# A change to a kernel

A Trainium2 kernel in raw Bass. Each change is traced through the code before it is run; then its result is given, and at the end why.

## The inputs

The reference program's inputs, by name, type and shape:

~~~text
x: float32 [128, 128, 128]
adj: float32 [128, 128, 128]
L0_gnn_Wq: float32 [128, 128]
L0_gnn_bq: float32 [128]
L0_gnn_Wk: float32 [128, 128]
L0_gnn_bk: float32 [128]
L0_gnn_Wv: float32 [128, 128]
L0_gnn_bv: float32 [128]
L0_gnn_Wo: float32 [128, 128]
L0_gnn_bo: float32 [128]
L0_ffn_Wr: float32 [128, 8]
L0_ffn_W1s: float32 [128, 512]
L0_ffn_b1s: float32 [512]
L0_ffn_W2s: float32 [512, 128]
L0_ffn_b2s: float32 [128]
L0_ffn_W1p: float32 [8, 128, 512]
L0_ffn_b1p: float32 [8, 512]
L0_ffn_W2p: float32 [8, 512, 128]
L0_ffn_b2p: float32 [8, 128]
~~~

## The kernel

This version passes the check below. Parts that the changes do not touch are left out, as marked.

~~~python
from contextlib import ExitStack
import concourse.bass as bass
from concourse import mybir
ALU = mybir.AluOpType
ACT = mybir.ActivationFunctionType
AX_X = mybir.AxisListType.X
F32 = mybir.dt.float32
U32 = mybir.dt.uint32
I32 = mybir.dt.int32
F16 = mybir.dt.float16
BF16 = mybir.dt.bfloat16
P = 128
NT = 128
GT = 4
NG = NT // GT
H = 8
HD = 16
VW = 2 * HD
HH = H // 2
NEG = -9000000000000000.0
EPS = 1e-5
E = 8
EA = E + 1
FC = 4
F = FC * P
TOP = 2
SHARED = E
UT = GT * P
WHOLE = TOP * NT * P // UT - E
HALF = UT // 2
NU = WHOLE + (TOP * NT * P - WHOLE * UT) // HALF + E
ROW = P + 2
REGION = NT * P + UT
assert REGION % P == 0 and (E - 1) * REGION // P + NT <= 2048
BLANK = E * REGION
SENT = NG - 5
KEPT = SENT + 2
SCALE_COLS = (NT + 1) * E
XS = 64.0
WS = 64.0
HS = 16.0
def attention_phase(nc, ctx, d, x_res, x_rows, row_words, logits, rt, row_sent, xT_dram, slots_dram):
    def sb(name, shape, dt=F32):
        return ctx.enter_context(nc.sbuf_tensor(name, shape, dt))
    def ps(name, shape, dt=F32):
        return ctx.enter_context(nc.psum_tensor(name, shape, dt))
    def sem(name):
        return ctx.enter_context(nc.semaphore(name))
# ... lines 49 to 52 left out
    wq, wk, wv, wo = (sb(n, [P, P]) for n in ("wq", "wk", "wv", "wo"))
    wr = sb("wr", [P, E])
    wr64 = sb("wr64", [P, E])
    wr16 = sb("wr16", [P, 2, E], F16)
    cols = sb("cols", [P, 3])
    parity = sb("parity", [P, 2])
    eq = sb("eq", [P, GT, E])
    key = sb("key", [P, GT])
    pick = rt.pick
    count = pick[:, :, GT]
    qb = sb("qb", [P, 1])
    kb = sb("kb", [P, 2])
    bv_mat = sb("bv_mat", [P, P])
    bo_rows = sb("bo_rows", [P, P])
    out_bias = sb("out_bias", [P, P])
    adj = sb("adj", [P, 2, GT, P])
    negmask = sb("negmask", [P, 2, GT, P], BF16)
    xn = sb("xn", [P, GT, P])
    xnT = sb("xnT", [P, GT * P])
    QT = sb("QT", [P, 2, GT * P])
    KT = sb("KT", [P, 2, 2, GT * P])
    V = sb("V", [P, 2, GT, H, VW])
    probs = sb("probs", [P, 2, H, P])
    pT = sb("pT", [P, 2, H, P])
    oT = sb("oT", [P, 2, P])
    attn = sb("attn", [P, 2, GT, H, HD])
    attnT = sb("attnT", [P, GT * P])
    xc2 = sb("xc2", [P, GT, P])
    x16 = sb("x16", [P, GT, 2, P], F16)
    xT = sb("xT", [P, 2, 2, GT * P], F16)
    bn1 = sb("bn1", [P, GT, 6])
    mv1 = sb("mv1", [P, 2, GT, 2])
    rs1 = sb("rs1", [P, 2, GT])
    bn2 = sb("bn2", [P, GT, 6])
    mv2 = sb("mv2", [P, GT, 2])
    ve1 = sb("ve1", [P, GT])
    ve2 = sb("ve2", [P, GT])
    half = sb("half", [P, GT])
    rs2s = sb("rs2s", [P, GT])
    smax = sb("smax", [P, H])
    turn = sb("turn_dve", [P, 1])
    rden = sb("rden", [P, H])
    S = ps("S", [P, 4, 512])
    PT = ps("PT", [P, HH, P])
    OD = ps("OD", [P, 512])
    ON = ps("ON", [P, 512])
    M0 = ps("M0", [P, 512])
    M16 = M0[:, :].bitcast(F16).rearrange("p (a t) -> p a t", a=2)
    S_heads = S[:, :, 0:2 * P].rearrange("p r (e k) -> p r e k", e=2)
    RANK = ON[:, H * VW:H * VW + GT * E].rearrange("p (j e) -> p j e", e=E)
    ON_heads = ON[:, 0:H * VW].rearrange("p (h c) -> p h c", h=H)
    consts = sem("consts")
    prep = sem("prep")
    bias_ps = sem("bias_ps")
    x_loaded = [sem("x_loaded0"), sem("x_loaded1")]
    adj_loaded = [sem("adj_loaded0"), sem("adj_loaded1")]
    names = ["bn1_done", "aggr1", "xn_ready", "mask_ready", "bias_added", "xT_ps", "xT_sb", "q_ps", "q_sb",
             "k_ps", "k_sb", "v_ps", "v_sb", "aT_ps", "aT_sb", "out_ps", "x2_done", "bn2_done", "aggr2", "rs1_done", "rs2_done", "ve1_done", "ve2_done", "rows_kept", "xc1_done", "xc2_done",
             "xs2_done", "hi_done", "split_done", "x2T_ps", "x2T_sb", "lg_ps", "lg_sb",
             "top_done", "eq_done", "keyed", "key_done", "pick_done", "rest_done", "rank_ps", "counted", "slot_terms", "slot_ready",
             "s_ps", "max_done", "sub_done", "exp_done", "pt_ps", "pt_sb", "pv_ps", "o_sb", "on_ps", "rec_done", "norm_done"]
    s = {n: sem(n) for n in names}
    def wait(eng, name, count):
        if not (isinstance(count, int) and count <= 0):
            eng.wait_ge(s[name], count)
    def set_up(eng, g):
        if not isinstance(g, int):
            eng.wait_ge(prep, 4)
    def has(g, off=0, n=NG):
        return not isinstance(g, int) or 0 <= g - off < n
    M0_ORDER = [("aT", 2, "aT_sb"), ("lg", 4, "lg_sb"), ("out", 2, "x2_done"), ("xT", -1, "xT_sb"),
                ("Q", -1, "q_sb"), ("K", -1, "k_sb"), ("V", -1, "v_sb"), ("x2T", 3, "x2T_sb")]
    def m0_free(pe, task, g):
        at = [t[0] for t in M0_ORDER].index(task)
        while True:
            at -= 1
            if at < 0:
                at, g = len(M0_ORDER) - 1, g - 1
                if isinstance(g, int) and g < -1:
                    return
            _, off, emptied = M0_ORDER[at]
            if has(g, off):
                wait(pe, emptied, g - off + 1)
                return
    ids_set = sem("ids_set")
    scan_steps = sem("scan_steps")
    xT_stored = [sem("xT_stored0"), sem("xT_stored1")]
    NCONST = 13
    distance = probs[:, :, :, :].rearrange("p b h k -> p (b h k)").bitcast(I32)[:, 0:SCALE_COLS]
    phase = pT[:, :, :, :].rearrange("p b h k -> p (b h k)").bitcast(I32)[:, 0:SCALE_COLS]
    nc_block = ctx.enter_context(nc.Block())
    @nc_block.sync
    def _(sp):
        for dst, src in ((ident[:], d["ident"]), (parity[:], d["parity"]), (wq[:], d["Wq"]), (wk[:], d["Wk"]),
                         (wv[:], d["Wv"]), (wo[:], d["Wo"]), (wr[:], d["Wr"]),
                         (cols[:, 0:1], d["bq"].unsqueeze(1)), (cols[:, 1:2], d["bk"].unsqueeze(1)),
                         (cols[:, 2:3], d["bv"].unsqueeze(1)),
                         (bo_rows[:], d["bo"].unsqueeze(0).to_broadcast([P, P])),
                         (rt.keys[:], d["rank_key"].unsqueeze(0).to_broadcast([P, E])),
                         (xc2[:, 0], d["before"])):
            sp.dma_start(dst, src).then_inc(consts, 16)
        def load_x(g, q):
            if not isinstance(g, int) or g >= 2:
                sp.wait_ge(x_loaded[q], g // 2 * 16 if isinstance(g, int) else (g - q) * 8)
            sp.dma_start(x_res[:, bass.ds(g * GT, GT), :],
                         d["x"][bass.ds(g * GT, GT)].rearrange("b t c -> t b c")).then_inc(x_loaded[q], 16)
        def load_adj(g, q):
            wait(sp, "mask_ready", g - 1)
            sp.dma_start(adj[:, q], d["adj"][bass.ds(g * GT, GT)].rearrange("b t c -> t b c")).then_inc(adj_loaded[q], 16)
        def store_xT(g, q):
            wait(sp, "x2T_sb", g + 1)
            sp.dma_start(xT_dram[bass.ds(g, 1)].rearrange("o p a t -> p o a t"),
                         xT[:, q].unsqueeze(1)).then_inc(xT_stored[q], 16)
        def keep_rows(g):
            wait(sp, "split_done", g + 1)
            sp.dma_start(x_rows[:, bass.ds(g * GT, GT), 0:2 * P], x16[:].rearrange("p j a c -> p j (a c)"))\
                .then_inc(s["rows_kept"], 16)
        load_x(0, 0)
        load_adj(0, 0)
# ... lines 172 to 194 left out
        for g in range(NG - 6, NG):
            store_xT(g, g % 2)
            if g + 1 < NG:
                keep_rows(g + 1)
        sp.wait_ge(s["rows_kept"], 16 * NG)
        sp.wait_ge(xT_stored[0], 16 * NG // 2)
        sp.wait_ge(xT_stored[1], 16 * NG // 2)
# ... lines 202 to 216 left out
    def _(pool):
# ... lines 218 to 224 left out
        def norm1(g, q):
            wait(pool, "aggr1", g + 1)
            wait(pool, "xT_ps", g)
            pool.tensor_scalar(ve1[:], mv1[:, q, :, 1], EPS, None, ALU.add).then_inc(s["ve1_done"], 1)
            wait(pool, "ve1_done", g + 1)
            pool.tensor_tensor(rs1[:, q], ve1[:], half[:], ALU.pow).then_inc(s["rs1_done"], 1)
            xg = x_res[:, bass.ds(g * GT, GT), :]
            pool.wait_ge(s["rs1_done"], 1)
            pool.tensor_tensor(xn[:], xg, mv1[:, q, :, 0:1].to_broadcast([P, GT, P]),
                               ALU.subtract).then_inc(s["xc1_done"], 1)
            wait(pool, "rs1_done", g + 1)
            wait(pool, "xc1_done", g + 1)
            pool.tensor_tensor(xn[:], xn[:], rs1[:, q].unsqueeze(2).to_broadcast([P, GT, P]),
                               ALU.mult).then_inc(s["xn_ready"], 1)
            set_up(pool, g)
            wait(pool, "xn_ready", g + 1)
# ... lines 241 to 244 left out
        def split(g):
            wait(pool, "aggr2", g + 1)
            wait(pool, "split_done", g)
            pool.tensor_scalar(ve2[:], mv2[:, :, 1], EPS, 1.0 / (XS * XS), ALU.add, ALU.mult).then_inc(s["ve2_done"], 1)
            wait(pool, "ve2_done", g + 1)
            pool.tensor_tensor(rs2s[:], ve2[:], half[:], ALU.pow).then_inc(s["rs2_done"], 1)
            pool.tensor_tensor(xc2[:], x_res[:, bass.ds(g * GT, GT), :], mv2[:, :, 0:1].to_broadcast([P, GT, P]),
                               ALU.subtract).then_inc(s["xc2_done"], 1)
            wait(pool, "rs2_done", g + 1)
            wait(pool, "xc2_done", g + 1)
            pool.tensor_tensor(xc2[:], xc2[:], rs2s[:].unsqueeze(2).to_broadcast([P, GT, P]),
                               ALU.mult).then_inc(s["xs2_done"], 1)
            set_up(pool, g)
            wait(pool, "x2T_ps", g)
            wait(pool, "rows_kept", 16 * g)
            wait(pool, "xs2_done", g + 1)
            pool.tensor_copy(x16[:, :, 0], xc2[:]).then_inc(s["hi_done"], 1)
            wait(pool, "hi_done", g + 1)
            pool.tensor_tensor(x16[:, :, 1], xc2[:], x16[:, :, 0], ALU.subtract).then_inc(s["split_done"], 1)
        def mask(g, q):
            pool.wait_ge(adj_loaded[q], (g // 2 + 1) * 16)
            wait(pool, "s_ps", (g - 1) * GT)
            pool.tensor_scalar(negmask[:, q], adj[:, q], 0.0, NEG, ALU.is_le, ALU.mult).then_inc(s["mask_ready"], 1)
        def scatter(g, j, paced=None):
            if paced is not None and paced < NT:
                wait(pool, "s_ps", paced + 1)
            wait(pool, "slot_ready", g + 1)
            wait(pool, "rows_kept", 16 * (g + 1))
            if g:
                pool.wait_ge(row_sent[j], 16 * g)
            pool.indirect_dma_start(slots_dram, bass.IndirectOffsetOnAxis(ap=rt.pair_slot[:, g * GT + j, 0:1], axis=0),
                                    row_words[:, g * GT + j, :], None).then_inc(row_sent[j], 16)
# ... lines 277 to 281 left out
        for g in range(NG + 3):
            late = has(g, 5) and g < NG
            if late:
                scatter(g - 5, 0, g * GT)
            if has(g, -1):
                mask(g + 1, (g + 1) % 2)
            if late:
                scatter(g - 5, 1, g * GT + 1)
            if has(g, -2):
                norm1(g + 2, g % 2)
            if late:
                scatter(g - 5, 2)
            if has(g, 2):
                split(g - 2)
            if late:
                scatter(g - 5, 3)
    @nc_block.vector
    def _(dve):
        dve.wait_ge(consts, 16 * NCONST)
        dve.wait_ge(prep, 4)
        dve.tensor_scalar(wr64[:], wr[:], WS, None, ALU.mult).then_inc(prep, 1)
        dve.tensor_scalar(bv_mat[:], ones[:], cols[:, 2:3], None, ALU.mult).then_inc(prep, 1)
        dve.tensor_scalar(qb[:], cols[:, 0:1], 0.25, None, ALU.mult).then_inc(prep, 1)
        dve.tensor_scalar(kb[:], parity[:], cols[:, 1:2], None, ALU.mult).then_inc(prep, 1)
        dve.wait_ge(prep, 8)
        dve.tensor_copy(wr16[:, 0], wr64[:]).then_inc(prep, 1)
        dve.wait_ge(prep, 9)
        dve.tensor_tensor(wr16[:, 1], wr64[:], wr16[:, 0], ALU.subtract).then_inc(prep, 1)
        dve.wait_ge(ids_set, 1)
        dve.tensor_scalar(phase, distance, E - 1, None, ALU.bitwise_and).then_inc(scan_steps, 1)
        dve.wait_ge(scan_steps, 1)
        dve.tensor_scalar(rt.later[:], phase, 0.0, None, ALU.is_equal).then_inc(scan_steps, 1)
        dve.wait_ge(scan_steps, 2)
        dve.scalar_tensor_tensor(out=rt.later[:], in0=distance, scalar=float(E), in1=rt.later[:],
                                 op0=ALU.is_ge, op1=ALU.mult).then_inc(scan_steps, 1)
        dve.tensor_copy(rt.before[:], xc2[:, 0]).then_inc(scan_steps, 1)
        dve.memset(rt.ones[:], 1.0).then_inc(scan_steps, 1)
        dve.tensor_scalar(rt.base[:], rt.keys[:], -float(REGION), float(E * REGION), ALU.mult, ALU.add).then_inc(scan_steps, 1)
        dve.wait_ge(scan_steps, 6)
        dve.tensor_scalar(count[:, 0], rt.base[:], 1.0 / P, None, ALU.mult).then_inc(s["counted"], 1)
        dve.wait_ge(bias_ps, 1)
        dve.tensor_tensor(out_bias[:], M0[:, 0:P], bo_rows[:], ALU.add).then_inc(prep, 1)
        def stats1(g, q):
            set_up(dve, g)
            dve.wait_ge(x_loaded[q], (g // 2 + 1) * 16 if isinstance(g, int) else (g - q) * 8 + 16)
            wait(dve, "xn_ready", g - 1)
            wait(dve, "aggr1", g)
            for j in range(GT):
                last = dve.bn_stats(bn1[:, j, :], x_res[:, g * GT + j, :])
            last.then_inc(s["bn1_done"], 1)
        def gather1(g, q):
            wait(dve, "bn1_done", g + 1)
            if not isinstance(g, int):
                dve.memset(turn[:], 0.0)
            for j in range(GT):
                last = dve.bn_aggr(mv1[:, q, j, :], bn1[:, j, :])
            last.then_inc(s["aggr1"], 1)
        def residual(g):
            wait(dve, "out_ps", g + 1)
            wait(dve, "bias_added", g + 1)
            xg = x_res[:, bass.ds(g * GT, GT), :]
            dve.tensor_tensor(xg, M0[:, :].rearrange("p (j c) -> p j c", j=GT), xg, ALU.add).then_inc(s["x2_done"], 1)
        def stats2(g):
            set_up(dve, g)
            wait(dve, "x2_done", g + 1)
            wait(dve, "aggr2", g)
            for j in range(GT):
                last = dve.bn_stats(bn2[:, j, :], x_res[:, g * GT + j, :])
            last.then_inc(s["bn2_done"], 1)
        def gather2(g):
            set_up(dve, g)
            wait(dve, "bn2_done", g + 1)
            wait(dve, "xs2_done", g)
            for j in range(GT):
                last = dve.bn_aggr(mv2[:, j, :], bn2[:, j, :])
            last.then_inc(s["aggr2"], 1)
        def normalise(t, g, q, j):
            wait(dve, "on_ps", t + 1)
            wait(dve, "norm_done", t)
            dve.reciprocal(rden[:], ON_heads[:, :, HD]).then_inc(s["rec_done"], 1)
            wait(dve, "rec_done", t + 1)
            if j == 0:
                wait(dve, "aT_ps", g - 1)
            dve.tensor_tensor(attn[:, q, j], ON_heads[:, :, 0:HD], rden[:].unsqueeze(2).to_broadcast([P, H, HD]),
                              ALU.mult).then_inc(s["norm_done"], 1)
        def softmax_shift(t, b):
            wait(dve, "s_ps", t + 1)
            wait(dve, "sub_done", t)
            dve.tensor_reduce(smax[:].rearrange("p (r e) -> p r e", e=2), S_heads, AX_X, ALU.max).then_inc(s["max_done"], 1)
            wait(dve, "max_done", t + 1)
            wait(dve, "pt_ps", 2 * (t - 1))
            dve.tensor_tensor(probs[:, b].rearrange("p (r e) k -> p r e k", e=2), S_heads,
                              smax[:].rearrange("p (r e) -> p r e", e=2).unsqueeze(3).to_broadcast([P, 4, 2, P]),
                              ALU.subtract).then_inc(s["sub_done"], 1)
        def choose(g, q):
            set_up(dve, g)
            lg = logits[:, bass.ds(g * GT, GT), :]
            top = rt.top1[:, bass.ds(g * GT, GT)]
            keys = rt.keys[:].unsqueeze(1).to_broadcast([P, GT, E])
            wait(dve, "lg_sb", g + 1)
            dve.tensor_reduce(top, lg, AX_X, ALU.max).then_inc(s["top_done"], 1)
            set_up(dve, g)
            wait(dve, "top_done", g + 1)
            dve.tensor_tensor(eq[:], lg, top.unsqueeze(2).to_broadcast([P, GT, E]), ALU.is_equal).then_inc(s["eq_done"], 1)
            wait(dve, "eq_done", g + 1)
            dve.tensor_tensor(eq[:], eq[:], keys, ALU.mult).then_inc(s["keyed"], 1)
            wait(dve, "keyed", g + 1)
            dve.tensor_reduce(key[:], eq[:], AX_X, ALU.max).then_inc(s["key_done"], 1)
            wait(dve, "key_done", g + 1)
            dve.tensor_tensor(pick[:, q, 0:GT], key[:].unsqueeze(2).to_broadcast([P, GT, E]), keys,
                              ALU.is_equal).then_inc(s["pick_done"], 1)
            set_up(dve, g)
            wait(dve, "pick_done", g + 1)
            dve.scalar_tensor_tensor(out=lg, in0=pick[:, q, 0:GT], scalar=-3.0e38, in1=lg,
                                     op0=ALU.mult, op1=ALU.add).then_inc(s["rest_done"], 1)
        def place(g, q, turned):
            wait(dve, "rank_ps", g + 1)
            wait(dve, "on_ps", turned)
            dve.tensor_tensor(eq[:], RANK, pick[:, q, 0:GT], ALU.mult).then_inc(s["slot_terms"], 1)
            with nc.allow_low_precision(reason="whole numbers up to 2048"):
                dve.tensor_reduce(count[:, 1 - q], pick[:, q].rearrange("p j e -> p e j"), AX_X, ALU.add).then_inc(s["counted"], 1)
            set_up(dve, g)
            wait(dve, "slot_terms", g + 1)
            with nc.allow_low_precision(reason="whole numbers below 2 ** 24"):
                dve.tensor_reduce(rt.pair_slot[:, bass.ds(g * GT, GT), 0], eq[:], AX_X, ALU.add).then_inc(s["slot_ready"], 1)
        def step(g, q):
            if isinstance(g, int) and g == -1:
                stats1(0, 0)
                gather1(0, 0)
                stats1(1, 1)
                gather1(1, 1)
                return
            for j in range(GT):
                t = g * GT + j
                if j == 0 and has(g, -2):
                    stats1(g + 2, q)
                if j == 2 and has(g, 2):
                    stats2(g - 2)
                if has(t, 0, NT):
                    softmax_shift(t, j % 2)
                if j == 1 and has(g, 2):
                    residual(g - 2)
                if j == 3 and has(g, 4):
                    place(g - 4, q, min(t - 2, NT) if isinstance(t, int) else t - 2)
                if has(t, 3, NT):
                    normalise(t - 3, g if j == 3 else g - 1, q if j == 3 else 1 - q, (j - 3) % GT)
                if j == 1 and has(g, 4):
                    choose(g - 4, q)
                if j == 0 and has(g, -2):
                    gather1(g + 2, q)
                if j == 2 and has(g, 2):
                    gather2(g - 2)
        pair_blocks(dve, step)
        choose(NG - 1, (NG - 1) % 2)
        place(NG - 1, (NG - 1) % 2, NT)
    @nc_block.scalar
    def _(act):
        act.wait_ge(prep, 8)
        def evac(task, g, q):
            if task == "xT":
                wait(act, "xT_ps", g + 1)
                act.activation(xnT[:], M0[:, :], ACT.Copy).then_inc(s["xT_sb"], 1)
            elif task == "Q":
                wait(act, "q_ps", g + 1)
                act.activation(QT[:, q], M0[:, :], ACT.Identity, bias=qb[:], scale=0.25).then_inc(s["q_sb"], 1)
            elif task == "K":
                wait(act, "k_ps", g + 1)
                act.activation(KT[:, q, 0], M0[:, :], ACT.Identity, bias=kb[:, 0:1], scale=parity[:, 0:1])
                act.activation(KT[:, q, 1], M0[:, :], ACT.Identity, bias=kb[:, 1:2],
                               scale=parity[:, 1:2]).then_inc(s["k_sb"], 1)
            elif task == "V":
                wait(act, "v_ps", g + 1)
                act.activation(V[:, q, :, :, 0:HD].rearrange("p j h c -> p (j h) c"),
                               M0[:, :].rearrange("p (j c) -> p j c", c=HD), ACT.Copy).then_inc(s["v_sb"], 1)
            elif task == "aT":
                wait(act, "aT_ps", g + 1)
                act.activation(attnT[:], M0[:, :], ACT.Copy).then_inc(s["aT_sb"], 1)
            elif task == "x2T":
                wait(act, "x2T_ps", g + 1)
                if not isinstance(g, int) or g >= 2:
                    act.wait_ge(xT_stored[q], g * 8 if q == 0 else (g - 1) * 8)
                act.activation(xT[:, q], M16, ACT.Copy).then_inc(s["x2T_sb"], 1)
            elif task == "lg":
                set_up(act, g)
                wait(act, "lg_ps", g + 1)
                act.activation(logits[:, bass.ds(g * GT, GT), :], M0[:, 0:GT * E].rearrange("p (j e) -> p j e", e=E),
                               ACT.Copy, scale=1.0 / (XS * WS)).then_inc(s["lg_sb"], 1)
        def keep_transposed(t, half):
            wait(act, "pt_ps", 2 * t + half + 1)
            if half == 0:
                wait(act, "pv_ps", t - 1)
            return PT[:, :, :]
        def step(g, q):
            for j in range(GT):
                t = g * GT + j
                b = {0: ("x2T", g - 4, q), 1: ("lg", g - 4, q), 2: ("xT", g + 1, 1 - q), 3: ("K", g + 1, 1 - q)}[j]
                a = {0: ("aT", g - 2, q), 1: None, 2: ("Q", g + 1, 1 - q), 3: ("V", g + 1, 1 - q)}[j]
                if has(b[1]):
                    evac(*b)
                if has(t, 1, NT):
                    act.activation(pT[:, (j - 1) % 2, 0:HH], keep_transposed(t - 1, 0), ACT.Copy).then_inc(s["pt_sb"], 1)
                if a and has(a[1]):
                    evac(*a)
                if has(t, 1, NT):
                    act.activation(pT[:, (j - 1) % 2, HH:H], keep_transposed(t - 1, 1), ACT.Copy).then_inc(s["pt_sb"], 1)
                if has(t, 0, NT):
                    wait(act, "sub_done", t + 1)
                    pr = probs[:, j % 2]
                    act.activation(pr, pr, ACT.Exp).then_inc(s["exp_done"], 1)
                if has(t, 2, NT):
                    wait(act, "pv_ps", t - 1)
                    act.activation(oT[:], OD[:, 0:2 * P].rearrange("p (a t) -> p a t", a=2), ACT.Copy).then_inc(s["o_sb"], 1)
        pair_blocks(act, step)
        evac("x2T", NG - 1, (NG - 1) % 2)
        evac("lg", NG - 1, (NG - 1) % 2)
    @nc_block.tensor
    def _(pe):
        pe.wait_ge(prep, 8)
        pe.matmul(M0[:, 0:P], bv_mat[:], wo[:], start=True, stop=True).then_inc(bias_ps, 1)
        pe.wait_ge(prep, 11)
        def m0_task(task, g, q, step_g):
            if task == "xT":
                wait(pe, "xn_ready", g + 1)
                m0_free(pe, task, step_g)
                for j in range(GT):
                    mm = pe.transpose(M0[:, j * P:(j + 1) * P], xn[:, j], ident[:])
                mm.then_inc(s["xT_ps"], 1)
            elif task in "QK":
                m0_free(pe, task, step_g)
                mm = pe.matmul(M0[:, :], (wq if task == "Q" else wk)[:], xnT[:], start=True, stop=True)
                mm.then_inc(s["q_ps" if task == "Q" else "k_ps"], 1)
            elif task == "V":
                m0_free(pe, task, step_g)
                for j in range(GT):
                    mm = pe.matmul(M0[:, j * P:(j + 1) * P], xnT[:, j * P:(j + 1) * P], wv[:], start=True, stop=True)
                mm.then_inc(s["v_ps"], 1)
            elif task == "aT":
                wait(pe, "norm_done", (g + 1) * GT)
                m0_free(pe, task, step_g)
                for j in range(GT):
                    mm = pe.transpose(M0[:, j * P:(j + 1) * P], attn[:, q, j].rearrange("p h c -> p (h c)"), ident[:])
                mm.then_inc(s["aT_ps"], 1)
            elif task == "out":
                wait(pe, "aT_sb", g + 1)
                m0_free(pe, task, step_g)
                for j in range(GT):
                    mm = pe.matmul(M0[:, j * P:(j + 1) * P], attnT[:, j * P:(j + 1) * P], wo[:], start=True, stop=True)
                mm.then_inc(s["out_ps"], 1)
            elif task == "x2T":
                wait(pe, "split_done", g + 1)
                m0_free(pe, task, step_g)
                for part in range(2):
                    for j in range(GT):
                        mm = pe.transpose(M16[:, part, j * P:(j + 1) * P], x16[:, j, part], ident16[:])
                mm.then_inc(s["x2T_ps"], 1)
            elif task == "lg":
                wait(pe, "x2T_sb", g + 1)
                m0_free(pe, task, step_g)
                for j in range(GT):
                    for n, (a, b) in enumerate(((0, 0), (0, 1), (1, 0))):
                        mm = pe.matmul(M0[:, j * E:(j + 1) * E], xT[:, q, a, j * P:(j + 1) * P],
                                       wr16[:, b], start=n == 0, stop=n == 2)
                mm.then_inc(s["lg_ps"], 1)
        def rank(g, q, tiles):
            wait(pe, "pick_done", g + 1)
            wait(pe, "counted", g + 1)
            wait(pe, "norm_done", tiles)
            pe.matmul(RANK, rt.before[:], pick[:, q, 0:GT], start=True, stop=False)
            pe.matmul(RANK, rt.ones[:], pick[:, q, GT].unsqueeze(1).to_broadcast([P, GT, E]), start=False, stop=False)
            for j in range(GT - 1):
                mm = pe.matmul(RANK[:, j + 1:GT], rt.ones[:], pick[:, q, j].unsqueeze(1).to_broadcast([P, GT - 1 - j, E]),
                               start=False, stop=j == GT - 2)
            mm.then_inc(s["rank_ps"], 1)
        def step(g, q):
            for j in range(GT):
                t = g * GT + j
                tasks = {0: (None, ("aT", g - 2, q), ("lg", g - 4, q)), 1: (None, ("out", g - 2, q), None),
                         2: (("xT", g + 1, 1 - q), ("Q", g + 1, 1 - q), ("K", g + 1, 1 - q)),
                         3: (None, ("V", g + 1, 1 - q), ("x2T", g - 3, 1 - q))}[j]
                if has(t, 0, NT):
                    if j == 0:
                        wait(pe, "k_sb", g + 1)
                        wait(pe, "mask_ready", g + 1)
                    wait(pe, "sub_done", t)
                    for r in range(4):
                        rows = slice(32 * r, 32 * r + 32)
                        pe.matmul(S_heads[:, r], QT[rows, q, j * P:(j + 1) * P], KT[rows, q, :, j * P:(j + 1) * P],
                                  start=True, stop=False)
                    for r in range(4):
                        mm = pe.matmul(S_heads[:, r], identb[:], negmask[:, q, j].unsqueeze(1).to_broadcast([P, 2, P]),
                                       start=False, stop=True)
                    mm.then_inc(s["s_ps"], 1)
                if j == 3 and has(g, 4):
                    rank(g - 4, q, min(t - 3, NT) if isinstance(t, int) else t - 3)
                if tasks[0] and has(tasks[0][1]):
                    m0_task(*tasks[0], g)
                if has(t, 1, NT):
                    wait(pe, "exp_done", t)
                    wait(pe, "pt_sb", 2 * (t - 1))
                    for h in range(HH):
                        mm = pe.transpose(PT[:, h], probs[:, (j - 1) % 2, h], ident[:])
                    mm.then_inc(s["pt_ps"], 1)
                if has(t, 3, NT):
                    wait(pe, "o_sb", t - 2)
                    wait(pe, "norm_done", t - 3)
                    for a in range(2):
                        mm = pe.transpose(ON[:, a * P:(a + 1) * P], oT[:, a], ident[:])
                    mm.then_inc(s["on_ps"], 1)
                if has(tasks[1][1]):
                    m0_task(*tasks[1], g)
                if has(t, 1, NT):
                    wait(pe, "pt_sb", 2 * (t - 1) + 1)
                    for h in range(HH):
                        mm = pe.transpose(PT[:, h], probs[:, (j - 1) % 2, HH + h], ident[:])
                    mm.then_inc(s["pt_ps"], 1)
                if has(t, 2, NT):
                    vq, vj = (q, j - 2) if j >= 2 else (1 - q, j + 2)
                    if vj == 0:
                        wait(pe, "v_sb", g + 1)
                    wait(pe, "pt_sb", 2 * (t - 1))
                    wait(pe, "o_sb", t - 2)
                    for a in range(2):
                        for r in range(HH):
                            mm = pe.matmul(OD[VW * r:VW * r + VW, a * P:(a + 1) * P], V[:, vq, vj, HH * a + r],
                                           pT[:, j % 2, HH * a + r], start=True, stop=True)
                    mm.then_inc(s["pv_ps"], 1)
                if tasks[2] and has(tasks[2][1]):
                    m0_task(*tasks[2], g)
        pair_blocks(pe, step)
        m0_task("lg", NG - 1, (NG - 1) % 2, NG + 3)
        rank(NG - 1, (NG - 1) % 2, NT)
def router_phase(nc, ctx, d, f, rt, logits, row_words, row_sent, xT_dram, slots_dram):
    def sb(name, shape, dt=F32):
        return ctx.enter_context(nc.sbuf_tensor(name, shape, dt))
    def sem(name):
        return ctx.enter_context(nc.semaphore(name))
    CH = 8
    CT = NT // CH
    eq = f.h16[:, 0, 0].rearrange("p c t -> p (c t)").bitcast(F32).rearrange("p (t e) -> p t e", e=E)
    pick2 = f.h16[:, 0, 1, 0:2].rearrange("p c t -> p (c t)").rearrange("p (t e) -> p t e", e=E)
# ... lines 622 to 624 left out
    NB = EA * FC + EA
    bias_rows = sb("bias_rows", [NB, P])
    R = f.Y[:, :].rearrange("p b j c -> p b (j c)")
# ... lines 628 to 641 left out
    def _(sp):
        sp.dma_start(f.hid[:, 0], d["W1s"]).then_inc(w_loaded[0], 16)
        sp.dma_start(f.hid[:, 1].rearrange("p (c d) -> p c d", c=FC),
                     d["W2s"].rearrange("(c p) d -> p c d", p=P)).then_inc(w_loaded[1], 16)
        sp.dma_start(f.ident[:], d["ident"]).then_inc(c_loaded, 16)
        sp.dma_start(bias_rows[0:E * FC], d["b1p"].rearrange("e (c p) -> (e c) p", p=P)).then_inc(c_loaded, 16)
        sp.dma_start(bias_rows[E * FC:EA * FC], d["b1s"].rearrange("(c p) -> c p", p=P)).then_inc(c_loaded, 16)
        sp.dma_start(bias_rows[EA * FC:EA * FC + E], d["b2p"]).then_inc(c_loaded, 16)
        sp.dma_start(bias_rows[EA * FC + E:NB], d["b2s"].unsqueeze(0)).then_inc(c_loaded, 16)
        for u in range(2):
            sp.dma_start(f.xT[:, u].unsqueeze(1), xT_dram[u:u + 1].rearrange("o p a t -> p o a t"))\
                .then_inc(f.xT_ready[u], 16)
    @block.scalar
    def _(act):
        for n, parts in enumerate(shared_parts):
            st = f.hid[:, n]
            act.wait_ge(w_loaded[n], 16)
            act.activation(st, st, ACT.Copy, scale=WS).then_inc(w_scaled, 1)
            act.wait_ge(w_scaled, n + 1)
            act.activation(parts[0], st, ACT.Copy).then_inc(w_hi, 1)
        act.wait_ge(biases_ps, 1)
        act.activation(f.biases[:], f.B6[:, 0:NB], ACT.Copy).then_inc(biases_sb, 1)
        act.wait_ge(diff_ready, 1)
        act.activation(rt.e2[:], diff[:], ACT.Exp).then_inc(exp2_ready, 1)
        act.wait_ge(exp2_ready, 1)
# ... lines 667 to 709 left out
    def _(dve):
        steps = [0]
        def then(ins):
            steps[0] += 1
            ins.then_inc(routed, 1)
            dve.wait_ge(routed, steps[0])
        def wide(v):
            return v.unsqueeze(2).to_broadcast([P, NT, E])
        def over_tiles(v):
            return v.unsqueeze(1).to_broadcast([P, NT, E])
# ... lines 720 to 722 left out
        then(dve.tensor_tensor(eq, logits[:], wide(m2[:]), ALU.is_equal))
        then(dve.tensor_tensor(eq, eq, keys, ALU.mult))
        then(dve.tensor_reduce(key[:], eq, AX_X, ALU.max))
        dve.tensor_tensor(pick2, wide(key[:]), keys, ALU.is_equal).then_inc(pick2_ready, 1)
        dve.wait_ge(counts_ps, 1)
        dve.tensor_copy(counts, chunk_counts.unsqueeze(2).to_broadcast([P, CH, P])).then_inc(counts_sb, 1)
        dve.wait_ge(ranks_ps, 1)
        then(dve.tensor_tensor(eq, R_tiles, pick2, ALU.mult))
        with nc.allow_low_precision(reason="whole numbers below 2 ** 24"):
            then(dve.tensor_reduce(rt.pair_slot[:, :, 1], eq, AX_X, ALU.add))
        then(dve.tensor_copy(rt.tot[:], totals))
class Ffn:
    def __init__(self, nc, ctx, logits):
        def ps(name, shape, dt=F32):
            return ctx.enter_context(nc.psum_tensor(name, shape, dt))
        def sb(name, shape, dt=F32):
            return ctx.enter_context(nc.sbuf_tensor(name, shape, dt))
# ... lines 740 to 756 left out
    def semaphores(self, nc, ctx, kind):
        def sem(name):
            return ctx.enter_context(nc.semaphore(f"{name}_{kind}"))
        self.xT_ready = [sem("xT_ready0"), sem("xT_ready1")]
        self.z_ps, self.gelu_done, self.hi_done, self.lo_done = sem("z_ps"), sem("gelu"), sem("hhi"), sem("hlo")
        self.y_ps, self.y_read, self.took_wait = sem("y_ps"), sem("y_read"), sem("took_wait")
        self.back_ps, self.back_read = sem("back_ps"), sem("back_read")
    def take_wait(self, pool, n):
        if not (isinstance(n, int) and n == 0):
            pool.wait_ge(self.took_wait, n)
        pool.tensor_tensor(self.turn_pool[:, 0:1], self.turn_pool[:, 1:2], self.turn_pool[:, 1:2],
                           ALU.add).then_inc(self.took_wait, 1)
    def hidden(self, pe, u, e, b, w=UT):
        for c in range(FC):
            if not (isinstance(u, int) and u == 0):
                pe.wait_ge(self.gelu_done, u * FC + (c + 1 - FC))
            for n, (k, m) in enumerate(((0, 0), (0, 1), (1, 0))):
                mm = pe.matmul(self.Z[:, c, 0:w], self.w1[:, k, :, c * P:(c + 1) * P][:, e, :], self.xT[:, b, m, 0:w],
                               start=n == 0, stop=n == 2)
            mm.then_inc(self.z_ps, 1)
    def output(self, pe, u, e, b, w=UT):
        pe.wait_ge(self.lo_done, u * FC + FC)
        if not (isinstance(u, int) and u < 2):
            pe.wait_ge(self.y_read, u - 1)
        for c in range(FC):
            for n, (k, m) in enumerate(((0, 0), (0, 1), (1, 0))):
                mm = pe.matmul(self.Yt[:, b, 0:w], self.w2[:, m, :, c][:, e, :], self.h16[:, b, k, c, 0:w],
                               start=c == 0 and n == 0, stop=c == FC - 1 and n == 2)
        mm.then_inc(self.y_ps, 1)
    def back(self, pe, u, b, w=UT):
        pe.wait_ge(self.y_read, u + 1)
        if not (isinstance(u, int) and u == 0):
            pe.wait_ge(self.back_read, u)
        for j in range(w // P):
            mm = pe.transpose(self.B7[:, j * P:(j + 1) * P], self.yT[:, b, j * P:(j + 1) * P], self.ident[:])
        mm.then_inc(self.back_ps, 1)
    def keep_yT(self, dve, u, e, b, w=UT):
        dve.wait_ge(self.y_ps, u + 1)
        if not (isinstance(u, int) and u < 2):
            dve.wait_ge(self.back_ps, u - 1)
        dve.tensor_scalar(self.yT[:, b, 0:w], self.Yt[:, b, 0:w], 1.0 / (HS * WS), self.b2[:, e], ALU.mult,
                          ALU.add).then_inc(self.y_read, 1)
    def activate(self, act, u, e, b, w=UT):
        def hi(c):
            act.wait_ge(self.gelu_done, u * FC + c + 1)
            if c == 0 and not (isinstance(u, int) and u < 2):
                act.wait_ge(self.y_ps, u - 1)
            act.activation(self.h16[:, b, 0, c, 0:w], self.hid[:, c, 0:w], ACT.Copy, scale=HS).then_inc(self.hi_done, 1)
        for c in range(FC):
            act.wait_ge(self.z_ps, u * FC + c + 1)
# ... lines 807 to 810 left out
            else:
                act.activation(self.turn[:], self.b1[:, 0, 0:1], ACT.Copy)
            act.activation(self.hid[:, c, 0:w], self.Z[:, c, 0:w], ACT.Gelu, bias=self.b1[:, e, c:c + 1],
                           scale=1.0 / (XS * WS)).then_inc(self.gelu_done, 1)
        hi(FC - 1)
    def lows(self, dve, u, b, w=UT):
        for c in range(FC):
            dve.wait_ge(self.hi_done, u * FC + c + 1)
            dve.scalar_tensor_tensor(out=self.h16[:, b, 1, c, 0:w], in0=self.hid[:, c, 0:w], scalar=HS,
                                     in1=self.h16[:, b, 0, c, 0:w], op0=ALU.mult, op1=ALU.subtract).then_inc(self.lo_done, 1)
def shared_phase(nc, ctx, d, f, rt, x_res, pair_weight, x_rows, row_words, row_sent, xT_dram, slots_dram):
    def sb(name, shape, dt=F32):
        return ctx.enter_context(nc.sbuf_tensor(name, shape, dt))
    def sem(name):
        return ctx.enter_context(nc.semaphore(name))
    NW = TOP * E
    NS = 4
# ... lines 828 to 831 left out
    FREED = 7
    STAGE = 12
# ... lines 834 to 855 left out
    U = NG
    w_src = [d["W1p"][e] for e in range(E)] + [d["W2p"][e].rearrange("(c p) d -> p c d", p=P) for e in range(E)]
    def w_parts(n):
        return [f.w1[:, k, n] if n < E else f.w2[:, k, n - E].rearrange("p c d -> p (c d)") for k in range(2)]
    def rows_gone(eng):
        for j in range(GT):
            eng.wait_ge(row_sent[j], 16 * (NG + FREED))
# ... lines 863 to 866 left out
        def stage_weight(n):
            if n >= NS:
                sp.wait_ge(w_split, n - NS + 1)
            st = stage[:, n % NS]
            sp.dma_start(st if n < E else st.rearrange("p (c d) -> p c d", c=FC), w_src[n]).then_inc(w_staged[n % NS], 16)
        def blank_rows(at):
            sp.dma_start(slots_dram[bass.ds(at, UT), :].rearrange("(p j) c -> p j c", p=P),
                         blank[:].unsqueeze(1).to_broadcast([P, GT, ROW])).then_inc(blanked, 16)
# ... lines 875 to 897 left out
        def scatter(t, k):
            j = t % GT
            pool.wait_ge(row_sent[j], 16 * (k * NG + t // GT))
            pool.indirect_dma_start(slots_dram, bass.IndirectOffsetOnAxis(ap=rt.pair_slot[:, t, k:k + 1], axis=0),
                                    row_words[:, t, :], None).then_inc(row_sent[j], 16)
# ... lines 903 to 924 left out
        def unit(u, b):
            pe.wait_ge(f.xT_ready[b], u * 8 + 16 if b == 0 else u * 8 + 8)
            f.hidden(pe, u, SHARED, b)
            if not (isinstance(u, int) and u < 1):
                f.output(pe, u - 1, SHARED, 1 - b)
            if not (isinstance(u, int) and u < 2):
                f.back(pe, u - 2, b)
# ... lines 932 to 942 left out
    def _(act):
        def unit(u, b):
            f.activate(act, u, SHARED, b)
        unit(0, 0)
        unit(1, 1)
        with act.Fori(1, U // 2) as r:
            unit(2 * r, 0)
            unit(2 * r + 1, 1)
    @block.vector
    def _(dve):
        steps = [0]
        def then(ins):
            steps[0] += 1
            ins.then_inc(tables, 1)
            dve.wait_ge(tables, steps[0])
        def add(u):
            dve.wait_ge(f.back_ps, u + 1)
            xg = x_res[:, u * GT:(u + 1) * GT, :]
            dve.tensor_tensor(xg, f.B7[:, :].rearrange("p (j c) -> p j c", j=GT), xg, ALU.add).then_inc(f.back_read, 1)
        def weights_of_pairs():
            then(dve.tensor_scalar(den[:], rt.e2[:], 1.0, None, ALU.add))
            then(dve.reciprocal(pair_weight[:, :, 0], den[:]))
            then(dve.tensor_tensor(pair_weight[:, :, 1], rt.e2[:], pair_weight[:, :, 0], ALU.mult))
        def units_of_experts():
            then(dve.tensor_tensor(count[:], rt.tot[:], rt.base[:], ALU.subtract))
# ... lines 968 to 976 left out
            then(dve.tensor_tensor(whole[:, 1:E], upto[:, 1:E], upto[:, 0:E - 1], ALU.subtract))
            then(dve.tensor_scalar(stride[:], whole[:, 0:E], -float(UT), float(REGION), ALU.mult, ALU.add))
            then(dve.scalar_tensor_tensor(out=need[:], in0=whole[:, 0:E], scalar=-float(UT), in1=count[:],
                                          op0=ALU.mult, op1=ALU.add))
            then(dve.tensor_scalar(need[:], need[:], float(HALF - 1), None, ALU.add))
            then(dve.tensor_copy(need_i[:], need[:]))
# ... lines 983 to 987 left out
            then(dve.tensor_tensor(half_stride[:], whole[:, 1:E + 1], whole[:, 0:E], ALU.subtract))
            then(dve.tensor_scalar(half_stride[:], half_stride[:], float(UT), float(REGION), ALU.mult, ALU.add))
            then(dve.scalar_tensor_tensor(out=half_stride[:], in0=need[:], scalar=-float(HALF), in1=half_stride[:],
                                          op0=ALU.mult, op1=ALU.add))
            then(dve.tensor_scalar(first[:, 0:1], whole[:, 0:1], float(UT), -float(WHOLE * HALF), ALU.mult, ALU.add))
            dve.tensor_copy(tail_at[:], rt.tot[0:1]).then_inc(tails_known, 1)
        def table_of_units():
            dve.wait_ge(c_loaded, 32)
            for units, ends, strides in ((slice(0, WHOLE), upto, stride), (slice(WHOLE, NU), last, half_stride)):
# ... lines 997 to 999 left out
                then(dve.tensor_tensor(terms[:, units], passed[:, units], strides[0:1].unsqueeze(1).to_broadcast([1, n, E]),
                                       ALU.mult))
            then(dve.tensor_reduce(expert_f[:], passed, AX_X, ALU.add))
            then(dve.tensor_reduce(start_f[:], terms, AX_X, ALU.add))
# ... lines 1004 to 1006 left out
            for units, rows in ((slice(0, WHOLE), UT), (slice(WHOLE, NU), HALF)):
                then(dve.scalar_tensor_tensor(out=start_f[:, units], in0=unit_ids[:, units], scalar=float(rows),
                                              in1=start_f[:, units], op0=ALU.mult, op1=ALU.add))
            then(dve.tensor_scalar(start_f[:], start_f[:], float(BLANK), None, ALU.min))
            then(dve.tensor_copy(rt.unit_start[:], start_f[:]))
        def split_weight(n):
            hi, lo = w_parts(n)
            dve.wait_ge(w_staged[n % NS], 16 * (n // NS + 1))
            dve.tensor_scalar(hi, stage[:, n % NS], WS, None, ALU.mult).then_inc(w_hi, 1)
            dve.wait_ge(w_hi, n + 1)
            dve.scalar_tensor_tensor(out=lo, in0=stage[:, n % NS], scalar=WS, in1=hi,
                                     op0=ALU.mult, op1=ALU.subtract).then_inc(w_split, 1)
        split = 0
        for u in range(U):
# ... lines 1021 to 1038 left out
def routed_phase(nc, ctx, d, f, x_rows, unit_expert, unit_start, slots_dram, pairs_dram):
    def sem(name):
        return ctx.enter_context(nc.semaphore(name))
    f.semaphores(nc, ctx, "r")
    spare = x_rows[:, :, :].rearrange("p t c -> p (t c)")
    NY = 2
    NIN = 8
    LEAD = 6
# ... lines 1047 to 1057 left out
    U = NU
    def octets(eng, unit):
        for u in range(NIN):
            unit(u, u, UT, UT, UT)
        with eng.Fori(1, WHOLE // NIN) as r:
            for n in range(NIN):
                unit(NIN * r + n, n, UT, UT, UT)
        for n in range(NIN):
            unit(WHOLE + n, n, HALF, HALF if n >= 1 else UT, HALF if n >= 2 else UT)
        with eng.Fori(WHOLE // NIN + 1, NU // NIN) as r:
            for n in range(NIN):
                unit(NIN * r + n, n, HALF, HALF, HALF)
    def turns(u, n, buffers):
        return (u - n) * (16 // buffers)
    def early(u, n=0):
        return isinstance(u, int) and u < n
    @block.sync
    def _(sp):
        def load(u, n, w, w1, w2):
            if not early(u, LEAD):
                sp.wait_ge(f.back_read, u + 1 - LEAD)
            row = sp.value_load(unit_start[0:1, bass.ds(u, 1)], min_val=0, max_val=BLANK)
            sp.dma_start_transpose(f.xT[:, n, :, 0:w], slot_halves[bass.ds(row, w), 0:2 * P]).then_inc(turned[n], 16)
            sp.dma_start(pair_of[n][:, 0:w // P].unsqueeze(2), slots_dram[bass.ds(row, w), P:P + 1].rearrange("(j p) o -> p j o", p=P),
                         allow_slow_non_contiguous=True)\
                .then_inc(numbers_in[n], 16)
        octets(sp, load)
    @block.gpsimd
    def _(pool):
        def send(u, n, w, w1, w2):
            pool.wait_ge(f.back_read, u + 1)
            pool.wait_ge(numbers_in[n], turns(u, n, NIN) + 16)
            f.take_wait(pool, u)
            for j in range(w // P):
                pool.indirect_dma_start(
                    pairs_dram,
                    bass.IndirectOffsetOnAxis(ap=pair_of[n][:, j:j + 1], axis=0),
                    y_sb[n % NY][:, j], None,
                    bounds_check=TOP * NT * P - 1, oob_is_err=False).then_inc(sent[n % NY], 16)
# ... lines 1097 to 1101 left out
        def expert(u):
            return pe.value_load(unit_expert[0:1, bass.ds(u, 1)], min_val=0, max_val=E - 1)
        def unit(u, n, w, w1, w2):
            pe.wait_ge(turned[n], turns(u, n, NIN) + 16)
            f.hidden(pe, u, expert(u), n, w)
            if not early(u, 1):
                f.output(pe, u - 1, expert(u - 1), 1 - n % 2, w1)
            if not early(u, 2):
                f.back(pe, u - 2, n % 2, w2)
# ... lines 1111 to 1115 left out
    def _(act):
        def unit(u, n, w, w1, w2):
            e = act.value_load(unit_expert[0:1, bass.ds(u, 1)], min_val=0, max_val=E - 1)
            f.activate(act, u, e, n % 2, w)
        octets(act, unit)
    @block.vector
    def _(dve):
        def sends_before(u, n, w):
            if w == UT:
                return turns(u, n, NY) * GT
            return turns(WHOLE, 0, NY) * GT + (turns(u, n, NY) - turns(WHOLE, 0, NY)) * (HALF // P)
        def keep_y(u, n, w):
            dve.wait_ge(f.back_ps, u + 1)
            if not early(u, NY):
                dve.wait_ge(sent[n], sends_before(u, n, w))
            dve.tensor_copy(y_sb[n][:, 0:w // P], f.B7[:, 0:w].rearrange("p (j c) -> p j c", c=P)).then_inc(f.back_read, 1)
        def keep_yT(u, b, w):
            e = dve.value_load(unit_expert[0:1, bass.ds(u, 1)], min_val=0, max_val=E - 1)
            f.keep_yT(dve, u, bass.ds(e, 1), b, w)
        def unit(u, n, w, w1, w2):
            f.lows(dve, u, n % 2, w)
            if not early(u, 1):
                keep_yT(u - 1, 1 - n % 2, w1)
            if not early(u, 2):
                keep_y(u - 2, n % NY, w2)
# ... lines 1141 to 1144 left out
def combine_phase(nc, ctx, x_res, pair_weight, pairs_dram, out):
    def sem(name):
        return ctx.enter_context(nc.semaphore(name))
    CT = 8
    NB = 3
    y = ctx.enter_context(nc.sbuf_tensor("y_pairs", [P, NB, TOP, CT, P], F32))
# ... lines 1151 to 1156 left out
    def _(sp):
        for i in range(steps):
            if i >= NB:
                sp.wait_ge(both_added, i - NB + 1)
            for k in range(TOP):
                sp.dma_start(y[:, i % NB, k], pairs[:, k, i * CT:(i + 1) * CT, :]).then_inc(loaded[i % NB], 16)
    @block.scalar
    def _(act):
        for i in range(steps):
            act.wait_ge(both_added, i + 1)
            act.dma_start(out[i * CT:(i + 1) * CT].rearrange("b t c -> t b c"),
                          x_res[:, i * CT:(i + 1) * CT, :]).then_inc(stored, 16)
        act.wait_ge(stored, 16 * steps)
    @block.vector
    def _(dve):
        for i in range(steps):
            dve.wait_ge(loaded[i % NB], 16 * TOP * (i // NB + 1))
            for k in range(TOP):
                if k:
                    dve.wait_ge(first_added, i + 1)
                for t in range(CT):
                    xt = x_res[:, i * CT + t, :]
                    ins = dve.scalar_tensor_tensor(out=xt, in0=y[:, i % NB, k, t],
                                                   scalar=pair_weight[:, i * CT + t, k:k + 1], in1=xt,
                                                   op0=ALU.mult, op1=ALU.add)
                ins.then_inc(both_added if k else first_added, 1)
class Routing:
    def __init__(self, nc, ctx):
        def sb(name, shape, dt=F32):
            return ctx.enter_context(nc.sbuf_tensor(name, shape, dt))
# ... lines 1187 to 1192 left out
        self.before = sb("before16", [P, P], F16)
# ... lines 1194 to 1198 left out
def build(nc, d, out):
    xT_dram = nc.dram_tensor("xT_dram", (NG, P, 2, UT), F16).ap()
    slots_dram = nc.dram_tensor("slots_dram", (BLANK + UT, ROW), U32).ap()
    pairs_dram = nc.dram_tensor("pairs_dram", (TOP * NT * P, P), F32).ap()
    with ExitStack() as whole:
        def sb(name, shape, dt=F32, ctx=whole):
            return ctx.enter_context(nc.sbuf_tensor(name, shape, dt))
        x_res = sb("x_res", [P, NT, P])
        pair_weight = sb("pair_weight", [P, NT, TOP])
        with ExitStack() as mid:
# ... lines 1209 to 1212 left out
            row_sent = [mid.enter_context(nc.semaphore(f"row_sent{i}")) for i in range(GT)]
# ... lines 1214 to 1225 left out
_INS = ["x", "adj"] + ["L0_gnn_" + n for n in ("Wq", "bq", "Wk", "bk", "Wv", "bv", "Wo", "bo")] + \
       ["L0_ffn_" + n for n in ("Wr", "W1s", "b1s", "W2s", "b2s", "W1p", "b1p", "W2p", "b2p")]
def kernel(**inputs):
# ... lines 1229 to 1235 left out
    even = (_np.arange(P) % 32 < HD).astype(_np.float32)
    arrays["parity"] = _np.stack([even, 1 - even], 1)
    arrays["before"] = _np.triu(_np.ones((P, P), _np.float32), 1)
    arrays["unit-ids"] = _np.arange(NU, dtype=_np.float32)
# ... lines 1240 to 1245 left out
    for name, a in arrays.items():
        fed[f"in_{name}_dram"] = a
        d[name.split("_")[-1] if name in _INS else name] = nc.dram_tensor(
            f"in_{name}_dram", a.shape, _mybir.dt.from_np(a.dtype), kind="ExternalInput").ap()
    out = nc.dram_tensor("out_0_dram", (NT, P, P), _mybir.dt.float32, kind="ExternalOutput").ap()
# ... lines 1251 to 1254 left out
~~~

## The check

Each version is built for the chip and then run in the instruction-level simulator with its race detector on. The run must end, and the outputs must be finite and agree with the reference within bounds. A version can fail by a data race, a semaphore race, a deadlock, NaN or inf, wrong values, a read of memory that it has not written, or a refusal by the build. The simulator fills memory that was never written with NaN and refuses most reads of bytes that still belong to an earlier tile.

## Change 1, to the kernel above

~~~diff
--- before.py
+++ after.py
@@ -107,7 +107,7 @@
     x_loaded = [sem("x_loaded0"), sem("x_loaded1")]
     adj_loaded = [sem("adj_loaded0"), sem("adj_loaded1")]
     names = ["bn1_done", "aggr1", "xn_ready", "mask_ready", "bias_added", "xT_ps", "xT_sb", "q_ps", "q_sb",
-             "k_ps", "k_sb", "v_ps", "v_sb", "aT_ps", "aT_sb", "out_ps", "x2_done", "bn2_done", "aggr2", "rs1_done", "rs2_done", "ve1_done", "ve2_done", "rows_kept", "xc1_done", "xc2_done",
+             "k_ps", "k_sb", "k_even", "v_ps", "v_sb", "aT_ps", "aT_sb", "out_ps", "x2_done", "bn2_done", "aggr2", "rs1_done", "rs2_done", "ve1_done", "ve2_done", "rows_kept", "xc1_done", "xc2_done",
              "xs2_done", "hi_done", "split_done", "x2T_ps", "x2T_sb", "lg_ps", "lg_sb",
              "top_done", "eq_done", "keyed", "key_done", "pick_done", "rest_done", "rank_ps", "counted", "slot_terms", "slot_ready",
              "s_ps", "max_done", "sub_done", "exp_done", "pt_ps", "pt_sb", "pv_ps", "o_sb", "on_ps", "rec_done", "norm_done"]
@@ -336,6 +336,9 @@
             for j in range(GT):
                 last = dve.bn_aggr(mv1[:, q, j, :], bn1[:, j, :])
             last.then_inc(s["aggr1"], 1)
+        def keep_K(g, q):
+            wait(dve, "k_ps", g + 1)
+            dve.tensor_scalar(KT[:, q, 0], M0[:, :], parity[:, 0:1], kb[:, 0:1], ALU.mult, ALU.add).then_inc(s["k_even"], 1)
         def residual(g):
             wait(dve, "out_ps", g + 1)
             wait(dve, "bias_added", g + 1)
@@ -410,6 +413,7 @@
                 gather1(0, 0)
                 stats1(1, 1)
                 gather1(1, 1)
+                keep_K(0, 0)
                 return
             for j in range(GT):
                 t = g * GT + j
@@ -417,6 +421,8 @@
                     stats1(g + 2, q)
                 if j == 2 and has(g, 2):
                     stats2(g - 2)
+                if j == 3 and has(g, -1):
+                    keep_K(g + 1, 1 - q)
                 if has(t, 0, NT):
                     softmax_shift(t, j % 2)
                 if j == 1 and has(g, 2):
@@ -446,7 +452,7 @@
                 act.activation(QT[:, q], M0[:, :], ACT.Identity, bias=qb[:], scale=0.25).then_inc(s["q_sb"], 1)
             elif task == "K":
                 wait(act, "k_ps", g + 1)
-                act.activation(KT[:, q, 0], M0[:, :], ACT.Identity, bias=kb[:, 0:1], scale=parity[:, 0:1])
+                wait(act, "k_even", g + 1)
                 act.activation(KT[:, q, 1], M0[:, :], ACT.Identity, bias=kb[:, 1:2],
                                scale=parity[:, 1:2]).then_inc(s["k_sb"], 1)
             elif task == "V":
@@ -512,6 +518,7 @@
                 mm.then_inc(s["q_ps" if task == "Q" else "k_ps"], 1)
             elif task == "V":
                 m0_free(pe, task, step_g)
+                wait(pe, "k_even", g + 1)
                 for j in range(GT):
                     mm = pe.matmul(M0[:, j * P:(j + 1) * P], xnT[:, j * P:(j + 1) * P], wv[:], start=True, stop=True)
                 mm.then_inc(s["v_ps"], 1)
@@ -561,6 +568,7 @@
                 if has(t, 0, NT):
                     if j == 0:
                         wait(pe, "k_sb", g + 1)
+                        wait(pe, "k_even", g + 1)
                         wait(pe, "mask_ready", g + 1)
                     wait(pe, "sub_done", t)
                     for r in range(4):
~~~

### Trace

1. Hunks in order.
   - `names` gains `k_even`, so one more semaphore is allocated.
   - New `keep_K(g, q)` on VectorE: waits `k_ps`, reads M0, `parity[:, 0:1]` and `kb[:, 0:1]`, writes `KT[:, q, 0]`, increments `k_even`.
   - It is called once in step -1 and once at j == 3 of step g, for g+1.
   - ScalarE's "K" branch loses its `KT[:, q, 0]` activation and gains a `k_even` wait.
   - TensorE's "V" task and the j == 0 score block each gain a `k_even` wait.

2. Operands and arithmetic. The old form was `ACT.Identity` with scale `parity[:, 0:1]` and bias `kb[:, 0:1]`. The new one is mult by the same scalar, then add the same bias, hence the same function up to rounding. Both pointer scalars are F32, as the Trainium skill's page on VectorE's scalar operands requires. Input [P, 512] fp32 is the only PSUM tensor; output `KT[:, q, 0]` is [P, 512] in SBUF. Legal.

3. Are `kb` and `parity` written before step -1? `parity` arrives under `consts`, which VectorE waits for first. `kb` is the fourth VectorE increment of `prep` after 4, and `dve.wait_ge(prep, 8)` precedes the later set-up. Closed.

4. Counts. The K matmul for group 0 is in TensorE step -1, j == 2, with buffer 1-q = 0; `keep_K(0, 0)` waits `k_ps >= 1`. At g=0, q=0: `keep_K(1, 1)` waits 2. At g=10: `keep_K(11, 1)` waits 12. `has(g, -1)` is true through g = NG-2 = 30, giving `keep_K(31, 1)` and a wait of 32. At g = 31 it is false, as is `has` for the K task. Increments total 32. ScalarE waits `k_even >= g+1` for the same group, V likewise, scores of group g likewise. Each count is met only by its own predecessors on one in-order queue. `pair_blocks` is partly left out, but `step` receives the same (g, q) form on all three engines.

5. Does the first trip deadlock? VectorE does stats and aggregation for groups 0 and 1, then blocks in `keep_K(0, 0)`. TensorE needs `xn_ready >= 1`, which comes from norm1(0) on `aggr1 >= 1`, already given. It also needs `prep >= 11`, given by `out_bias` before the steps. Then xT, ScalarE's `xT_sb`, Q, `q_sb`, K follow without VectorE. `k_ps` reaches 1. Closed.

6. Does a middle trip deadlock, with VectorE stopped before softmax of t = 4g+3? Take g=10, t=43.
   - TensorE at j == 2 (t=42) waits `sub_done` 42, `exp_done` 42, `o_sb` 40, `norm_done` 39. VectorE has then finished softmax 42 (count 43) and normalise(39) (count 40).
   - xT(11) needs `xn_ready` 12, from norm1(11) in GpSimd's iteration 9, on aggregation from VectorE step 9. M0 needs `x2_done` of group 8, issued at j == 1 of step 10.
   - Q needs `xT_sb`; K needs `q_sb`, both in ScalarE's j == 2 slot. Second-half transposes need `pt_sb` 83, also from that slot.
   - None needs VectorE work after `keep_K`.
   - ScalarE at j == 3 waits `k_even` 12, then goes on; its j == 2 exp needed `sub_done` 43, already done.
   - TensorE before V at t=43 needs `norm_done` 40 in `rank`, given, and `exp_done` 43, given by ScalarE's j == 2.
   The chain is acyclic.

7. PSUM bank of M0. The Trainium skill's PSUM page makes two engines on one bank and quadrant a collision, reads included. Could VectorE and ScalarE read M0 together? ScalarE's odd half waits `k_even`, incremented on completion of VectorE's read; the Q evacuation finished before K was written, by `q_sb`. V overwrites only after `k_sb` and `k_even`. Closed on both sides.

8. KT reuse. `keep_K(11, 1)` overwrites group 9's even half. Group 9's score matmuls precede K(11) on TensorE, and matmuls complete in program order, so `k_ps >= 12` covers those reads. The odd half remains ScalarE's, disjoint bytes. New readers: scores of group g wait both `k_sb` and `k_even`. Is the even half unwritten at the first score? `k_even >= 1` closes that.

9. Semaphores. `names` goes from 54 to 55; with about fifteen visible others in this phase, the 256 on the core, of which some are reserved, are not near. No SBUF or PSUM is added. In the loop `keep_K` takes one register-valued wait, like `residual`'s two; its operands are static in q.

10. Weighing. No fault was found. The riskiest access is VectorE's new read of M0 beside ScalarE's odd half and TensorE's V write; `wait(act, "k_even", g + 1)` and `wait(pe, "k_even", g + 1)` close it. The new stall before softmax forms no cycle by steps 5 and 6. The left-out part of `pair_blocks` is the remaining doubt. The forecast is a pass.

Verdict before the run: it passes the check (chance of passing: 90 in 100).

### Result

The version passed the check.

## Why change 1 passed

A near version failed with a data race:

~~~text
PsumBankConflict: PSUM bank conflict (core 0): Activation READ(M0) and the earlier DVE READ(M0) both use PSUM bank 7, partitions 0-31, and nothing orders them: the earlier instruction is DVE instruction #31 and engine Activation is only synchronized with DVE instructions through #22.
[cut]
~~~

From that version to this one:

~~~diff
--- before.py
+++ after.py
@@ -453,4 +453,5 @@
             elif task == "K":
                 wait(act, "k_ps", g + 1)
+                wait(act, "k_even", g + 1)
                 act.activation(KT[:, q, 1], M0[:, :], ACT.Identity, bias=kb[:, 1:2],
                                scale=parity[:, 1:2]).then_inc(s["k_sb"], 1)
~~~

The place most easily broken is M0's bank right after the K matmul. VectorE's `keep_K` reads `M0[:, :]` on `wait(dve, "k_ps", g + 1)`, and ScalarE's odd-half activation reads the same bank on the same count. With `k_ps` alone both may start together. The Trainium skill's PSUM page states the deciding rule: two different engines on one bank and 32-partition quadrant collide, reads against reads included, and the hardware does not arbitrate.

`wait(act, "k_even", g + 1)` keeps it right. `k_even` is incremented by the VectorE instruction that reads M0, so ScalarE starts only after it completes. Since `k_sb` then follows `k_even`, TensorE's `k_sb` waits also cover both halves.

The near version lacks exactly that line. Its message names `Activation READ(M0)` and `the earlier DVE READ(M0)`, bank 7, partitions 0-31, with Activation synchronized only through DVE instruction #22 while the reader is #31. These are likely the odd-half activation and the `keep_K(0, 0)` read; the message does not name the source lines. In the kernel before the change ScalarE made both of M0's reads for the K halves, so one in-order queue kept them apart. Whether the near version collides on a chip was not run; the page measured such read pairs as errors with wrong data.

The trace in hindsight. The forecast was right. Step 7 decided it: it asked whether VectorE and ScalarE could read M0 together and closed it with the `k_even` wait, the line whose absence failed in the near version. The recount agrees: `names` goes from 54 to 55, `k_even` is incremented 32 times, and at t=43 `rank` needs `norm_done` 40. Step 2 is loosely worded: the page requires that two pointer scalars share a dtype, not that they be F32. Step 4 leaned on `pair_blocks` and called it partly left out, though its definition is not printed at all; step 5 took the norm1(0) call from left-out lines without saying so. The simulator pass settles the doubt about `pair_blocks` and shows no deadlock in that run.

To carry over. When part of a PSUM evacuation moves to a second engine, check that the second engine's read of the same bank and quadrant is ordered after the first one's completion, for example by a semaphore incremented by the first reader, because a shared wait on the producer does not separate them.
